# A change to a kernel

A Trainium2 kernel in raw Bass. Each change is traced through the code before it is run; then its result is given, and at the end why.

## The inputs

From the reference program:

~~~python
kernel_name = 'mk_cond_seq_d2_seqx_r8_a44a9b'
~~~

The reference program's inputs, by name, type and shape:

~~~text
x: float32 [16, 128, 128]
cond_1024: float32 [16, 128]
mask_BxS_bk1: bool [16, 128]
L0_cond_norm1_w: float32 [128]
L0_cond_film1_w: float32 [128, 256]
L0_cond_film1_b: float32 [256]
L0_cond_q_w: float32 [128, 128]
L0_cond_q_b: float32 [128]
L0_cond_k_w: float32 [128, 128]
L0_cond_k_b: float32 [128]
L0_cond_v_w: float32 [128, 128]
L0_cond_v_b: float32 [128]
L0_cond_proj_w: float32 [128, 128]
L0_cond_proj_b: float32 [128]
L0_cond_norm2_w: float32 [128]
L0_cond_film2_w: float32 [128, 256]
L0_cond_film2_b: float32 [256]
L0_cond_mlp_w1: float32 [128, 512]
L0_cond_mlp_b1: float32 [512]
L0_cond_mlp_w2: float32 [512, 128]
L0_cond_mlp_b2: float32 [128]
L1_cond_qkv_w: float32 [384, 128]
L1_cond_qkv_b: float32 [384]
L1_cond_proj_w: float32 [128, 128]
L1_cond_proj_b: float32 [128]
L1_cond_fc1_w: float32 [512, 128]
L1_cond_fc1_b: float32 [512]
L1_cond_fc2_w: float32 [128, 512]
L1_cond_fc2_b: float32 [128]
L1_cond_ada_w: float32 [768, 128]
L1_cond_ada_b: float32 [768]
~~~

## The kernel

This version passes the check below. Parts that the changes do not touch are left out, as marked.

~~~python
from contextlib import ExitStack
import concourse.bass as bass
from concourse import mybir
F32 = mybir.dt.float32
F32R = mybir.dt.float32r
BF16 = mybir.dt.bfloat16
I32 = mybir.dt.int32
ALU = mybir.AluOpType
ACT = mybir.ActivationFunctionType
AX = mybir.AxisListType
B, N, C = 16, 128, 128
H, HD = 16, 8
F = 4 * C
FC = F // C
G = 4
EPS = 1e-6
# ... lines 17 to 24 left out
_W = [("cond", B), ("film1", 2 * C), ("cols0", 16), ("film2", 2 * C), ("qt", C), ("kt", C), ("vt", C),
# ... lines 26 to 38 left out
def build(nc, x, weights, rows, mask, gates, out):
    with ExitStack() as ctx:
# ... lines 41 to 46 left out
        xs = sb("xs", [N, B, C])
        xb = sb("xb", [N, B, C])
        agg = sb("agg", [N, G, 2])
        mean = sb("mean", [N, 2, B])
        rstd = sb("rstd", [N, 4, B])
        var_eps = sb("var_eps", [N, 4, B])
        mean_sq = sb("mean_sq", [N, G])
        bn = sb("bn", [N, G, 6])
        bn_c = sb("bn_c", [N, 2, 6])
        square_sum = sb("square_sum", [N, G])
# ... lines 57 to 59 left out
        ident = sb("ident", [128, 128])
        xn = [sb(f"xn{u}", [N, G, C]) for u in range(2)]
        hT = [sb(f"hT{u}", [C, G, N]) for u in range(2)]
        scale = sb("scale", [C, 4, B])
        shift = sb("shift", [C, 4, B])
# ... lines 65 to 79 left out
        hid = [sb(f"hid{u}", [128, FC, G, N]) for u in range(2)]
        gmul = [sb(f"gmul{u}", [N, G, C]) for u in range(2)]
        cond_e = sb("cond_e", [C, B])
        cond_s = sb("cond_s", [C, B])
        cond_r = sb("cond_r", [C, B])
        silu = sb("silu", [C, B])
# ... lines 86 to 110 left out
        gated = [sb(f"gated{u}", [N, C]) for u in range(2)]
        ps = ctx.enter_context(nc.psum_tensor("ps", [128, 8, 512], F32))
        a_products = ps.rearrange("p b n -> p (b n)")[:, 3 * 512 - 129:3 * 512 + 387].rearrange("p (g c) -> p g c", g=G)
        def bank(i):
            return ps[:, i, :].rearrange("p (g n) -> p g n", g=G)
        def w(name, size=C, at=0):
            a = W_AT[name] + at
            return W[:, a:a + size]
        def row(name, size=C, at=0):
            a = R_AT[name] + at
            return R[:, a:a + size]
        def col(name, j):
            return w(name, 1, j)
        COL = {"q_b": 0, "k_b": 1, "v_b": 2, "n1": 3, "n2": 4, "film1": 5, "film2": 7, "mlp_b1": 9}
# ... lines 125 to 131 stand in the diff
            c_S c_max c_NT c_nm c_nms0 c_nms1 c_T c_exp c_PV c_oT c_T2 c_rden c_on c_T3 c_onT c_pr c_at c_ga c_res c_st
            d_var d_pow d_xn d_xb d_T d_h d_M1 d_gelu d_M2 d_gm d_gp d_res d_w2""".split()
        s = {n: sem(n) for n in names}
        PER_GROUP = 2 * G + 2
        def stats_end(k, g):
            n = G * k + g
            return PER_GROUP * (n - 1)
        FILM_BANK = (2, 7)
        K_BANK = (7, 6, 6, 6)
        V_BANK = (4, 6, 6, 6)
        block = ctx.enter_context(nc.Block())
        @block.sync
        def _(sp):
            def load_x(g):
                sp.dma_start(xs[:, G * g:G * g + G], x[:, G * g:G * g + G]).then_inc(s[f"x_in{g}"], 16)
            load_x(0)
            sp.dma_start(W[:, W_AT["qt"]:W_AT["x_end"]], weights[:, W_AT["qt"]:W_AT["x_end"]]).then_inc(s["w_attn0"], 16)
            load_x(1)
            load_x(2)
            sp.dma_start(R[:, :], rows.partition_broadcast(128)).then_inc(s["rows_in"], 16)
            load_x(3)
            for n, (a, b) in enumerate((("ada", "q1"), ("mlp1", "m_end"), ("q1", None))):
                a, b = W_AT[a], W_AT[b] if b else W_ALL
                sp.dma_start(W[:, a:b], weights[:, a:b]).then_inc(s[("w_ada", "w_mlp0", "w_block1")[n]], 16)
            sp.dma_start(mask_i, mask.rearrange("b n -> (b n)").partition_broadcast(128)).then_inc(s["mask_in"], 16)
            zeros = gate[:, B // 2:B].rearrange("n b g c -> n (b g c)")
            sp.wait_ge(s["zero_ok"], 1)
            for to in (q_pad, k_pad):
                sp.dma_start(to[:].rearrange("p t b n -> p t (b n)"), zeros.unsqueeze(1).broadcast_to((128, 4, B * N)))\
                    .then_inc(s["pad_zero"], 16)
            sp.wait_ge(s["pad_zero"], 32)
            sp.wait_ge(s["aug_ok"], 3)
            sp.dma_start(aug_rows.rearrange("k b n -> b k n"), aug[:]).then_inc(s["aug_out"], 16)
            sp.wait_ge(s["gate_ok"], 1)
            sp.dma_start(gates, gate_rows[:].rearrange("b g c -> b (g c)")).then_inc(s["gate_out"], 16)
            sp.wait_ge(s["aug_out"], 16)
            for k, (to, at) in enumerate(((q_pad, MASK_ROW), (k_pad, MASK_ROW), (k_pad, MAX_ROW))):
                sp.dma_start(to[at:128:TILE].rearrange("r t b n -> r t (b n)"),
                             aug_rows[k].rearrange("b n -> (b n)").partition_broadcast(4).unsqueeze(1)
                             .broadcast_to((4, 4, B * N))).then_inc(s["aug_in"], 16)
            sp.wait_ge(s["gate_out"], 16)
            sp.wait_ge(s["maskb_ok"], 1)
            sp.dma_start(gate[:], gates.rearrange("b f -> (b f)").partition_broadcast(128)).then_inc(s["gate_in"], 16)
            def spread(to, of, g, signal):
                sp.dma_start(to[0:128:STEP, :, G * g:G * g + G], of[:]).then_inc(s[signal], 16)
            def spread_q(g):
                sp.wait_ge(s["c_q"], g + 1)
                spread(q_pad, q_sb, g, "c_qs")
            def spread_k(g):
                sp.wait_ge(s["c_k"], g + 1)
                spread(k_pad, k_sb, g, "c_ks")
            def shift(b):
                sp.wait_ge(s["c_nm"], b + 1)
                sp.dma_start(q_pad[MAX_ROW:128:TILE, :, b], nmT[b % 2][:]).then_inc(s["c_nms" + "01"[b % 2]], 16)
            spread_q(0)
            spread_k(0)
            for b in range(B):
                if b and b % G == 0 and b // G + 1 < B // G:
                    spread_q(b // G + 1)
                if b % G == 1 and b // G + 1 < B // G:
                    spread_k(b // G + 1)
# ... lines 193 to 202 stand in the diff
            def transposes(dst, src, signal):
                for j in range(G):
                    ins = nc.tensor.transpose(dst[:, j], src[:, j], ident[:])
                ins.then_inc(signal, 1)
            def warm(n):
                for _ in range(n):
                    mm(ps[:, 3, 0:N], ident[:], ident[:], start=True, stop=True, skip_group_check=True)
            def film(k):
                for j in range(2):
                    ins = mm(ps[:, FILM_BANK[k], B * (2 * k + j):B * (2 * k + j) + B], w(("film1", "film2")[k], C, C * j),
                             w("cond", B), start=True, stop=True, skip_group_check=True)
                ins.then_inc(s["film_mm"], 1)
            def a_first_norm():
                for j in range(G):
                    pe.wait_ge(s[("a_xn", "a_xd")[j % 2]], j // 2 + 1)
                    ins = nc.tensor.transpose(bank(0 if j < 2 else 4)[:, j], xn[0][:, j], ident[:])
                    if j % 2:
                        ins.then_inc(s[("a_TA", "a_T")[j // 2]], 1)
            def a_first_query():
                pe.wait_ge(s["fold_ok"], 1)
                for half in range(2):
                    pe.wait_ge(s[("a_hd", "a_h")[half]], 1)
                    ins = mm(ps[:, 1, 2 * N * half:2 * N * half + 2 * N], key_mat, hT[0][:, 2 * half:2 * half + 2],
                             start=True, stop=True, skip_group_check=True)
                ins.then_inc(s["a_Q"], 1)
            def a_norm(g):
                pe.wait_ge(s["a_xn"], g + 2)
# ... lines 230 to 235 stand in the diff
                pe.wait_ge(s["wvp_ok"], 1)
                if g:
                    pe.wait_ge(s["a_v"], g)
                    pe.wait_ge(s["a_true"], 2 * g)
                for j in js:
                    ins = mm(a_products[:, j], hT[g % 2][:, j], wvp, start=True, stop=True, skip_group_check=True)
                    if j == G - 1:
                        ins.then_inc(s["a_V"], 1)
            def a_scores(g):
                u = g % 2
                pe.wait_ge(s["a_qT"], g + 1)
                for j in range(G):
                    ins = mm(bank(4 + 3 * u)[:, j], qT[u][:, j], hT[u][:, j], start=True, stop=True, skip_group_check=True)
                ins.then_inc(s["a_S"], 1)
            def a_turn(g):
                pe.wait_ge(s["a_exp"], G * (g + 1))
                transposes(bank(5), p0[g % 2], s["a_PT"])
            def a_weighted(g):
# ... lines 254 to 256 left out
                for j in range(G):
                    ins = mm(bank(6)[:, j], pT0[g % 2][:, j], v0[g % 2][:, j, 0:C], start=True, stop=True, skip_group_check=True)
                ins.then_inc(s["a_PV"], 1)
            def m_norm(p, g, t_bank):
                pe.wait_ge(s[p + "xn"], g + 1)
                if g:
                    pe.wait_ge(s[p + "h"], g)
                transposes(bank(t_bank), xn[g % 2], s[p + "T"])
            def b_up(g, fs=range(FC)):
                for f in fs:
                    if f == 0:
                        pe.wait_ge(s["b_h"], g + 1)
                    if g:
                        pe.wait_ge(s["b_gelu"], FC * (g - 1) + f + 1)
                    elif f == 2:
                        pe.wait_ge(s["a_true"], 8)
                        pe.wait_ge(s["a_v"], 4)
                    mm(ps[:, f, :], w("mlp1", C, C * f), hT[g % 2][:], start=True, stop=True).then_inc(s["b_M1"], 1)
            def b_down(g, js=range(G)):
                pe.wait_ge(s["b_gelu"], FC * (g + 1))
                if g:
                    pe.wait_ge(s["b_res"], g)
                for j in js:
                    for f in range(FC):
                        ins = mm(bank(5)[:, j], hid[g % 2][:, f, j], w("mlp2", C, C * f),
# ... lines 282 to 293 stand in the diff
                if n == 5:
                    pe.wait_ge(s["c_oT"], 2 * B)
                elif n > 5:
                    pe.wait_ge(s["d_gelu"], n - 4)
                mm(ps[:, UP_BANK[n], :], w("fc1", C, C * f), hT[g % 2][:], start=True, stop=True)\
                    .then_inc(s["d_M1"], 1)
            def d_down(g, o_bank, js=range(G)):
                pe.wait_ge(s["d_gelu"], FC * (g + 1))
                if g > 1:
                    pe.wait_ge(s["d_gm"], g - 1)
                for j in js:
                    for f in range(FC):
                        ins = mm(bank(o_bank)[:, j], hid[g % 2][:, f, j], w("fc2", C, C * f),
                                 start=(f == 0), stop=(f == FC - 1), skip_group_check=True)
                    if j % 2:
                        ins.then_inc(s["d_M2"], 1)
            def d_last(j, o_bank):
                pe.wait_ge(s["d_w2"], j - 1)
                for f in range(FC):
                    ins = mm(bank(o_bank)[:, j], hid[1][:, f, j], hc[j % 2][:, f], start=(f == 0), stop=(f == FC - 1),
                             skip_group_check=True)
                ins.then_inc(s["d_M2"], 1)
            def turn_x(b):
# ... lines 317 to 321 left out
                nc.tensor.transpose(dst, xc[b % 4][:], ident[:]).then_inc(s["c_Tx"], 1)
# ... lines 323 to 327 left out
            def project_v(g):
                for j in range(G):
                    ins = mm(bank(V_BANK[g])[:, j], hc[g % 2][:, j], w("v1"), start=True, stop=True,
# ... lines 331 to 338 left out
            def heads(held, moved, b, r, t, to):
                some = slice(TILE * r, TILE * r + TILE)
                return mm(bank(to)[:, t], held[some, t, b], moved[some, t, b], start=True, stop=True, skip_group_check=True)
# ... lines 342 to 384 left out
            def turn_maxima(b):
                pe.wait_ge(s["c_max"], 4 * b + 4)
                nc.tensor.transpose(ps[0:16, 6 if b else 7, 3 * N:4 * N], nm[b % 2][:], ident[:]).then_inc(s["c_NT"], 1)
# ... lines 388 to 396 left out
            def back_a(b):
# ... lines 398 to 402 left out
                for e in range(2):
                    ins = nc.tensor.transpose(ps[:, 6, 128 * e:128 * e + 128], oT[b % 2][:, e], ident[:])
                ins.then_inc(s["c_T2"], 1)
            def back_b(b):
                pe.wait_ge(s["c_on"], b + 1)
                if b > 1:
                    pe.wait_ge(s["c_at"], b - 1)
                nc.tensor.transpose(ps[:, 7, N:2 * N], on[b % 2][:].rearrange("n h d -> n (h d)"), ident[:]).then_inc(s["c_T3"], 1)
            def back_c(b):
                pe.wait_ge(s["c_onT"], b + 1)
                mm(ps[:, 7, 0:C], onT[b % 2][:], w("proj1"), start=True, stop=True).then_inc(s["c_pr"], 1)
            def between(b):
                g = b - 1
                if g % G < 3 and g != 2 and g // G + 1 < B // G:
                    pe.wait_ge(s[("c_q", "c_k", "c_v")[g % G]], g // G + 2)
                if b == 13:
# ... lines 419 to 424 stand in the diff
                if b >= 5:
                    back_b(b - 5)
                if b + LEAD < B:
                    pe.wait_ge(s["c_h"], b + LEAD)
                    if b in (2, 3):
                        second_value(b - 2)
                    turn_x(b + LEAD)
                if b >= 6:
                    back_c(b - 6)
            def behind(b):
                if b >= 3:
                    pe.wait_ge(s["c_v"], max(2, (b - 3) // G + 1))
                    pe.wait_ge(s["c_h"], min(b + LEAD + 1, B))
                    if b >= 5:
                        pe.wait_ge(s["c_onT"], b - 4)
                    if b >= 6:
                        pe.wait_ge(s["c_at"], b - 5)
# ... lines 442 to 448 stand in the diff
                if g < B // G and b % G < 3 and b != 2:
                    if b:
                        pe.wait_ge(s["c_nm"], b)
                    if b >= 4:
                        pe.wait_ge(s["c_on"], b - 3)
                    (project_q, project_k, project_v)[b % G](g)
            pe.wait_ge(s["ident_ok"], 2)
            warm(10)
            pe.wait_ge(s["w_film"], 16)
            film(0)
            warm(2)
            pe.wait_ge(s["w_attn0"], 16)
            pe.wait_ge(s["qcol_ok"], 1)
            at = 2 * N
            for lhs, rhs, size in ((w("qt"), col("cols0", COL["k_b"]), 1), (w("qt"), w("kt"), C),
                                   (w("kt"), col("cols0", COL["q_b"]), 1), (qcol[:], col("cols0", COL["k_b"]), 1)):
                ins = mm(ps[:, 6, at:at + size], lhs, rhs, start=True, stop=True, skip_group_check=True)
                at += size
# ... lines 467 to 470 left out
            mm(ps[:, 5, 0:C], w("vt"), w("proj"), start=True, stop=True, skip_group_check=True).then_inc(s["wvp_mm"], 1)
            pe.wait_ge(s["bcol_ok"], 1)
            pe.wait_ge(s["fold_ok"], 1)
            mm(ps[:, 6, 0:C], bcol[:], w("proj"), start=True, stop=True, skip_group_check=True).then_inc(s["wvp_mm"], 1)
# ... lines 475 to 478 left out
            a_value(0, range(2, G))
            for g in range(4):
                a_scores(g)
                if g == 1:
                    pe.wait_ge(s["bias_ok"], 1)
                if g:
                    a_weighted(g - 1)
                if g < 3:
                    a_query(g + 1)
                    a_value(g + 1)
                    if g < 2:
                        a_norm(g + 2)
                    a_turn(g)
# ... lines 492 to 499 stand in the diff
            pe.wait_ge(s["silu_ok"], 1)
            for n, j in enumerate((1, 4, 0, 3)):
                ins = mm(ps[:, 7, B * n:B * n + B], w("ada", C, C * j), silu[:], start=(n == 0), stop=True,
                         skip_group_check=True)
            for n, j in enumerate((2, 5)):
                mm(ps[0:B, 7, C * n + C:C * n + 2 * C], silu[:], w("ada", C, C * j), start=False, stop=True,
                   skip_group_check=True)
            pe.wait_ge(s["w_block1"], 16)
            pe.wait_ge(s["bcol_ok"], 2)
            mm(ps[:, 7, 3 * C:4 * C], bcol1[:], w("proj1"), start=False, stop=True, skip_group_check=True)\
                .then_inc(s["ada_mm"], 1)
            b_down(0)
            b_up(1, range(2))
            m_norm("b_", 2, 4)
            b_up(1, range(2, FC))
            b_up(2)
# ... lines 516 to 521 left out
            pe.wait_ge(s["pbias_ok"], 1)
            project_k(0)
            b_up(3)
            project_v(0)
            pe.wait_ge(s["aug_in"], 3 * 16)
            pe.wait_ge(s["c_k"], 1)
            pe.wait_ge(s["b_gelu"], FC * 4)
# ... lines 529 to 539 left out
            pe.wait_ge(s["c_nm"], 1)
# ... lines 541 to 543 left out
            for b in range(2, B):
# ... lines 545 to 548 left out
                if b in (12, 13):
                    pe.wait_ge(s["c_nm"], b)
                    pe.wait_ge(s["c_on"], b - 3)
                    pe.wait_ge(s["d_xn"], 1)
                    for j in range(2 * (b - 12), 2 * (b - 12) + 2):
                        ins = nc.tensor.transpose(bank(6)[:, j], xn[0][:, j], ident[:])
                    ins.then_inc(s["d_T" if b == 13 else "d_turned"], 1)
# ... lines 556 to 596 left out
            for f in range(1, FC):
                d_up(1, f)
            d_down(0, 5)
            for f in range(FC):
# ... lines 601 to 604 left out
            for f in range(FC):
# ... lines 606 to 612 left out
        def _(act):
# ... lines 614 to 618 left out
            for j in range(2, G):
                a(gtmp[:, j], xs[:, j], ACT.Square, accum_out=first_sum[:, j - 2:j - 1]).then_inc(s["a_sq0"], 1)
            act.wait_ge(s["w_film"], 16)
            a(cond_e[:], w("cond", B), ACT.Exp, scale=-1.0).then_inc(s["silu_e"], 1)
            act.wait_ge(s["ident_ok"], 2)
            a(bcol[:], ident[:], ACT.Identity, bias=col("cols0", COL["v_b"]), scale=0.0).then_inc(s["bcol_ok"], 1)
            def affine(p, g, k, src, js=range(G)):
                act.wait_ge(s[p + "T"], g + 1)
                for j in js:
                    b = G * g + j
                    ins = a(hT[g % 2][:, j], src[:, j], ACT.Identity, bias=shift[:, k, b:b + 1],
                            scale=scale[:, k, b:b + 1])
                ins.then_inc(s[p + "h"], 1)
            def a_q(g):
                act.wait_ge(s["a_Q"], g + 1)
                a(qT[g % 2], bank(1), ACT.Identity, bias=query_key).then_inc(s["a_qT"], 1)
# ... lines 635 to 637 left out
            def a_exp(g):
                u = g % 2
                act.wait_ge(s["a_true"], 2 * g + 2)
                for j in range(G):
                    a(p0[u][:, j], bank(4 + 3 * u)[:, j], ACT.Exp, bias=emax[:, u, j:j + 1],
                      accum_out=aden[:, u, j:j + 1]).then_inc(s["a_exp"], 1)
            act.wait_ge(s["x_in1"], 16)
            act.wait_ge(s["a_sq0"], 2)
            for j in range(G):
                a(gtmp[:, j], xs[:, G + j], ACT.Square, accum_out=square_sum[:, j:j + 1]).then_inc(s["a_sq"], 1)
            act.wait_ge(s["fold_mm"], 1)
            a(folded[:, C:2 * C + 3], ps[:, 6, 2 * N:3 * N + 3], ACT.Copy, scale=C ** -0.5).then_inc(s["fold_ok"], 1)
            act.wait_ge(s["film_ok"], 1)
            affine("a_", 0, 0, bank(4), range(2, G))
            act.wait_ge(s["wvp_mm"], 1)
            a(wvp[:, 0:C], ps[:, 5, 0:C], ACT.Copy).then_inc(s["wvp_ok"], 1)
            act.wait_ge(s["a_pow"], 2)
            for j in range(2, G):
# ... lines 656 to 662 stand in the diff
                if g < 3:
                    a_q(g + 1)
                if g < 2:
                    affine("a_", g + 2, 0, bank(0))
                if g < 3:
                    a_v(g + 1)
                if g == 2:
                    affine("b_", 0, 1, bank(4))
            def b_gelus(g, fs=range(FC)):
                for f in fs:
                    act.wait_ge(s["b_M1"], FC * g + f + 1)
                    if g > 1:
                        act.wait_ge(s["b_M2"], g - 1)
                    a(hid[g % 2][:, f], bank(f), ACT.Gelu, bias=col("cols0", COL["mlp_b1"] + f)).then_inc(s["b_gelu"], 1)
            b_gelus(0)
            affine("b_", 1, 1, bank(4))
            b_gelus(1, range(2))
            affine("b_", 2, 1, bank(4))
            b_gelus(1, range(2, FC))
            b_gelus(2)
            affine("b_", 3, 1, bank(4))
            def front_h(b):
                act.wait_ge(s["c_Tx"], {0: G, G: LEAD + 1}.get(b, b + 1))
                act.wait_ge(s["ada_ok"], 1)
                src = ps[:, 6, N * (b % G):N * (b % G) + N] if b < LEAD + 1 else ps[:, 7, 2 * N:3 * N]
                a(hc[b // G % 2][:, b % G], src, ACT.Identity, bias=shift[:, 2, b:b + 1],
                  scale=scale[:, 2, b:b + 1]).then_inc(s["c_h"], 1)
            def front_k(g):
# ... lines 691 to 693 left out
                a(k_sb[:], bank(K_BANK[g]), ACT.Identity, bias=col("cols1", COL1["k_b"])).then_inc(s["c_k"], 1)
# ... lines 695 to 707 left out
            def weights_of(b, r, of):
                act.wait_ge(s["c_T"], 2 * b + (1 if b < B - 2 and r > 1 or r == 2 else 2))
                a(pT[b % 2][:, r], bank(of), ACT.Exp, scale=HD ** -0.5).then_inc(s["c_exp"], 1)
# ... lines 711 to 726 left out
            def step(b):
# ... lines 728 to 748 left out
                elif b % G == 2 and b > 2 and b // G + 1 < B // G:
                    front_v(b // G + 1)
            def d_gelu(g, f):
                n = FC * g + f
# ... lines 753 to 755 left out
                a(hid[g % 2][:, f], bank(UP_BANK[n]), ACT.Gelu_apprx_tanh, bias=col("cols1", COL1["fc1"] + f))\
# ... lines 757 to 761 left out
            act.wait_ge(s["c_vinit"], 2)
# ... lines 763 to 767 left out
            for b in range(1, B):
                step(b)
                if b in (12, 13):
                    act.wait_ge(s["d_T" if b == 13 else "d_turned"], 1)
                    for j in range(2 * (b - 12), 2 * (b - 12) + 2):
                        ins = a(hT[0][:, j], bank(6)[:, j], ACT.Identity, bias=shift[:, 3, j:j + 1],
                                scale=scale[:, 3, j:j + 1])
                    ins.then_inc(s["d_h" if b == 13 else "d_half"], 1)
# ... lines 776 to 782 left out
            turned_o(B - 4)
            projected(B - 5)
            a(spare[:], spare[:], ACT.Gelu_apprx_tanh)
            turned_o(B - 3)
            projected(B - 4)
            d_gelu(0, 0)
            d_gelu(0, 1)
            turned_o(B - 2)
            projected(B - 3)
            d_gelu(0, 2)
            turned_o(B - 1)
            projected(B - 2)
            d_gelu(0, 3)
            projected(B - 1)
# ... lines 797 to 802 stand in the diff
            v.memset(half[:], -0.5).then_inc(s["half_ok"], 1)
            v.memset(spare[:], 0.0).then_inc(s["spare_ok"], 1)
            def batch_statistics(k, g, js):
                base = stats_end(k, g) - PER_GROUP
                if base:
                    dve.wait_ge(s["stats_ok"], base)
                for j in js:
                    v.bn_stats(bn[:, j], xs[:, G * g + j]).then_inc(s["stats_ok"], 1)
            def statistics(k, g):
                batch_statistics(k, g, range(G))
                moments(k, g)
            def moments(k, g):
                ok = s["stats_ok"]
                base = stats_end(k, g) - PER_GROUP
                for j in range(G):
                    dve.wait_ge(ok, base + j + 1)
# ... lines 819 to 825 stand in the diff
                        .then_inc(ok, 1)
                else:
                    v.tensor_copy(mean[:, 0, G * g:G * g + G], agg[:, :, 0]).then_inc(ok, 1)
                    v.tensor_scalar(ve, agg[:, :, 1], EPS, None, ALU.add).then_inc(ok, 1)
            def d_norm(g):
                dve.wait_ge(s["d_pow"], g + 1)
                if g > 1:
                    dve.wait_ge(s["d_T"], g - 1)
                for j in range(G):
                    b = G * g + j
                    ins = v.tensor_scalar(xn[g % 2][:, j], xs[:, b], stat[:, b, 0:1], rstd[:, 3, b:b + 1],
                                          ALU.subtract, ALU.mult)
                ins.then_inc(s["d_xn"], 1)
            def film(k):
                dve.wait_ge(s["film_mm"], k + 1)
                c, n = (("film1", "n1"), ("film2", "n2"))[k]
                v.tensor_scalar(scale[:, k, :], ps[:, FILM_BANK[k], 2 * B * k:2 * B * k + B], col("cols0", COL[c]), 1.0,
                                ALU.add, ALU.add).then_inc(s["film_one"], 1)
                v.tensor_scalar(shift[:, k, :], ps[:, FILM_BANK[k], 2 * B * k + B:2 * B * k + 2 * B],
                                col("cols0", COL[c] + 1), None, ALU.add).then_inc(s["film_one"], 1)
                dve.wait_ge(s["film_one"], 2 * k + 2)
                v.tensor_scalar(scale[:, k, :], scale[:, k, :], col("cols0", COL[n]), None, ALU.mult)\
                    .then_inc(s["film_ok"], 1)
            dve.wait_ge(s["x_in0"], 16)
            for j in range(2):
                v.bn_stats(bn[:, j], xs[:, j]).then_inc(s["a_first"], 1)
            for j in range(2):
                dve.wait_ge(s["a_first"], j + 1)
                v.bn_aggr(agg[:, j], bn[:, j]).then_inc(s["a_first"], 1)
            dve.wait_ge(s["a_first"], 4)
            v.tensor_tensor(mean_sq[:, 0:2], agg[:, 0:2, 0], agg[:, 0:2, 0], ALU.mult).then_inc(s["a_first"], 1)
            dve.wait_ge(s["a_first"], 5)
            v.scalar_tensor_tensor(out=var_eps[:, 0, 0:2], in0=agg[:, 0:2, 1], scalar=EPS, in1=mean_sq[:, 0:2],
                                   op0=ALU.add, op1=ALU.add).then_inc(s["a_first"], 1)
            film(0)
            dve.wait_ge(s["a_pow"], 1)
            for j in (1, 3):
                v.tensor_scalar(xn[0][:, j], xs[:, j], rstd[:, 0, j:j + 1], None, ALU.mult).then_inc(s["a_xd"], 1)
            dve.wait_ge(s["a_TA"], 1)
            dve.wait_ge(s["film_ok"], 1)
            for j in range(2):
                ins = v.tensor_scalar(hT[0][:, j], bank(0)[:, j], scale[:, 0, j:j + 1], shift[:, 0, j:j + 1],
                                      ALU.mult, ALU.add)
            ins.then_inc(s["a_hd"], 1)
            dve.wait_ge(s["x_in2"], 16)
            statistics(0, 2)
            dve.wait_ge(s["wvp_mm"], 2)
# ... lines 873 to 884 stand in the diff
                v.tensor_reduce(amax[:, u, :], bank(4 + 3 * u), AX.X, ALU.max, negate=True).then_inc(s["a_max"], 1)
                dve.wait_ge(s["a_max"], g + 1)
                dve.wait_ge(s["a_v"], g + 1)
                row_term = a_products[:, :, C]
                v.scalar_tensor_tensor(out=amax[:, u, :], in0=amax[:, u, :], scalar=query_bias, in1=row_term,
                                       op0=ALU.subtract, op1=ALU.subtract).then_inc(s["a_true"], 1)
                dve.wait_ge(s["a_true"], 2 * g + 1)
                v.scalar_tensor_tensor(out=emax[:, u, :], in0=amax[:, u, :], scalar=query_bias, in1=row_term,
                                       op0=ALU.add, op1=ALU.add).then_inc(s["a_true"], 1)
            def a_turn(g):
                dve.wait_ge(s["a_PT"], g + 1)
                v.tensor_copy(pT0[g % 2][:], bank(5)).then_inc(s["a_pT"], 1)
            def a_residual(g):
                u = g % 2
                dve.wait_ge(s["a_exp"], G * (g + 1))
                v.reciprocal(arden[:, u, :], aden[:, u, :]).then_inc(s["a_rden"], 1)
                dve.wait_ge(s["a_rden"], g + 1)
                dve.wait_ge(s["a_xb"], g + 1)
                dve.wait_ge(s["a_PV"], g + 1)
                for j in range(G):
                    b = G * g + j
                    v.scalar_tensor_tensor(out=xs[:, b], in0=bank(6)[:, j], scalar=arden[:, u, j:j + 1], in1=xb[:, b],
                                           op0=ALU.mult, op1=ALU.add).then_inc(s["a_res"], 1)
# ... lines 908 to 913 stand in the diff
                a_residual(g - 1)
                dve.wait_ge(s["a_res"], G * g)
                batch_statistics(1, g - 1, range(G))
                a_turn(g)
                moments(1, g - 1)
            a_residual(3)
            dve.wait_ge(s["a_res"], 4 * G)
            statistics(1, 3)
            def b_residual(g):
                b = G * g
                dve.wait_ge(s["b_M2"], g + 1)
                dve.wait_ge(s["b_xb"], g + 1)
                n = 3 if g == 3 else G
                v.tensor_tensor(xs[:, b:b + n], bank(5)[:, 0:n], xb[:, b:b + n], ALU.add).then_inc(s["b_res"], 1)
                dve.wait_ge(s["b_res"], g + 1)
            def last_residual():
                dve.wait_ge(s["b_M2"], 5)
                v.tensor_tensor(xs[:, B - 1], ps[:, 6, 0:C], xb[:, B - 1], ALU.add).then_inc(s["b_res"], 1)
                dve.wait_ge(s["b_res"], 5)
            def d_residual(g, j, n):
# ... lines 934 to 936 left out
                o = bank(DOWN_BANK[g % 2])[:, rows]
                v.tensor_tensor(gmul[g % 2][:, rows], o, gate[:, b:b + n, 1, :], ALU.mult).then_inc(s["d_gm"], 1)
                dve.wait_ge(s["d_gm"], g + 1 + j // 2)
                dve.wait_ge(s["d_xb"], g + 1)
                v.tensor_tensor(xs[:, b:b + n], gmul[g % 2][:, rows], xb[:, b:b + n], ALU.add).then_inc(s["d_res"], 1)
            dve.wait_ge(s["ada_mm"], 1)
            for n, j in enumerate((1, 4, 0, 3)):
                dst = scale[:, 2 + n, :] if n < 2 else shift[:, n, :]
                ins = v.tensor_scalar(dst, ps[:, 7, B * n:B * n + B], col("cols1", COL1["ada"] + j),
                                      1.0 if n < 2 else 0.0, ALU.add, ALU.add)
            ins.then_inc(s["ada_ok"], 1)
            v.tensor_tensor(gate_rows[:].rearrange("b g c -> b (g c)"), ps[0:B, 7, C:3 * C], row("gate_b", 2 * C)[0:B, :],
                            ALU.add).then_inc(s["gate_ok"], 1)
            v.tensor_tensor(pbias1[:], ps[:, 7, 3 * C:4 * C], row("proj1_b"), ALU.add).then_inc(s["pbias_ok"], 1)
            b_residual(0)
            statistics(2, 0)
            def front_q(g):
                dve.wait_ge(s["c_Q"], g + 1)
                dve.wait_ge(s["maskb_ok"], 1)
                if g:
                    dve.wait_ge(s["c_qs"], 16 * g)
                v.scalar_tensor_tensor(out=q_sb[:], in0=bank(6), scalar=col("cols1", COL1["q_b"]),
                                       in1=mask_b[:, G * g:G * g + G], op0=ALU.add, op1=ALU.mult).then_inc(s["c_q"], 1)
            def maximum(b, r, of):
                dve.wait_ge(s["c_S"], 2 * b + 1 + r // 2)
                v.tensor_reduce(nm[b % 2][:, 4 * r:4 * r + 4], bank(of), AX.X, ALU.max, negate=True).then_inc(s["c_max"], 1)
            def turned_max(b):
                dve.wait_ge(s["c_NT"], b + 1)
                v.tensor_copy(nmT[b % 2][:], ps[0:16, 6 if b else 7, 3 * N:4 * N]).then_inc(s["c_nm"], 1)
            def normalise(b):
                o = ps[:, 6, 0:256].rearrange("n (h z) -> n h z", z=16)
                dve.wait_ge(s["c_T2"], b + 1)
                v.reciprocal(rden[b % 2][:], o[:, :, HD]).then_inc(s["c_rden"], 1)
                dve.wait_ge(s["c_rden"], b + 1)
                v.tensor_tensor(on[b % 2][:], o[:, :, 0:HD], rden[b % 2][:].unsqueeze(2).broadcast_to((N, 16, HD)), ALU.mult)\
                    .then_inc(s["c_on"], 1)
            def next_statistics(b):
                dve.wait_ge(s["c_res"], b + 1)
                v.bn_stats(bn_c[:, b % 2], xs[:, b]).then_inc(s["c_st"], 1)
# ... lines 976 to 995 left out
            def d_affine(g, of):
                dve.wait_ge(s["d_T"], g + 1)
                for j in range(G):
                    b = G * g + j
                    ins = v.tensor_scalar(hT[g % 2][:, j], bank(of)[:, j], scale[:, 3, b:b + 1], shift[:, 3, b:b + 1],
                                          ALU.mult, ALU.add)
# ... lines 1002 to 1014 left out
            for b in range(2, B):
# ... lines 1016 to 1018 left out
                elif b == 3:
# ... lines 1020 to 1043 left out
            for j in (2, 3):
# ... lines 1045 to 1047 left out
                v.tensor_tensor(xs[:, b], bank(6 if j == 2 else 2)[:, j], xb[:, b], ALU.add).then_inc(s["d_res"], 1)
        @block.gpsimd
        def _(pool):
            p = nc.gpsimd
            p.memset(ident[:], 0.0).then_inc(s["ident_ok"], 1)
            pool.wait_ge(s["ident_ok"], 1)
            p.affine_select(out=ident[:], in_=ident[:], compare_op=ALU.not_equal, fill=1.0, base=0,
                            pattern=[[-1, 128]], channel_multiplier=1).then_inc(s["ident_ok"], 1)
            p.memset(aug[:, 2, :], 1.0).then_inc(s["aug_ok"], 1)
            p.memset(gate[:, B // 2:B].rearrange("n b g c -> n (b g c)"), 0.0).then_inc(s["zero_ok"], 1)
            def root(k, g, signal):
                if k == 0 and g == 0:
                    pool.wait_ge(s["a_sq0"], 2)
                    p.tensor_scalar(var_eps[:, 0, 2:G], first_sum[:], 1.0 / C, EPS, ALU.mult, ALU.add).then_inc(s["a_ms0"], 1)
                    pool.wait_ge(s["a_ms0"], 1)
                    pool.wait_ge(s["a_first"], 6)
                elif k == 0 and g == 1:
# ... lines 1065 to 1070 stand in the diff
                    pool.wait_ge(s["c_st"], 2 * G * (g + 1))
                    p.tensor_scalar(var_eps[:, k, G * g:G * g + G], stat[:, G * g:G * g + G, 1], 1.0, EPS, ALU.mult, ALU.add)\
                        .then_inc(s["d_var"], 1)
                    pool.wait_ge(s["d_var"], g + 1)
                pool.wait_ge(s["half_ok"], 1)
                p.tensor_tensor(rstd[:, k, G * g:G * g + G], var_eps[:, k, G * g:G * g + G], half[:, 0:G], ALU.pow)\
                    .then_inc(signal, 1)
            def bias_add(g, bias, signal):
                b = G * g
                p.tensor_tensor(xb[:, b:b + G], xs[:, b:b + G], bias.unsqueeze(1).broadcast_to((N, G, C)), ALU.add)\
                    .then_inc(signal, 1)
            def norm(k, g, p_, js=range(G)):
                root(k, g, s[p_ + "pow"])
                pool.wait_ge(s[p_ + "pow"], g + 1)
                if g > 1:
                    pool.wait_ge(s[p_ + "T"], g - 1)
                elif k == 1:
                    pool.wait_ge(s["a_T"], g + 3)
                for j in js:
                    b = G * g + j
                    ins = p.tensor_scalar(xn[g % 2][:, j], xs[:, b], rstd[:, k, b:b + 1], 0.0, ALU.mult, ALU.add)
                ins.then_inc(s[p_ + "xn"], 1)
            pool.wait_ge(s["ident_ok"], 2)
            pool.wait_ge(s["w_film"], 16)
            p.tensor_scalar(qcol[:], ident[:], 0.0, col("cols0", COL["q_b"]), ALU.mult, ALU.add).then_inc(s["qcol_ok"], 1)
            root(0, 0, s["a_pow"])
            pool.wait_ge(s["a_pow"], 1)
            for j in (0, 2):
                p.tensor_scalar(xn[0][:, j], xs[:, j], rstd[:, 0, j:j + 1], 0.0, ALU.mult, ALU.add).then_inc(s["a_xn"], 1)
            norm(0, 1, "a_", range(2))
            norm(0, 2, "a_")
            pool.wait_ge(s["bias_ok"], 1)
            bias_add(0, bias_a[:], s["a_xb"])
            norm(0, 3, "a_")
# ... lines 1105 to 1113 left out
            p.tensor_scalar(bcol1[:], ident[:], 0.0, col("cols1", COL1["v_b"]), ALU.mult, ALU.add).then_inc(s["bcol_ok"], 1)
            pool.wait_ge(s["mask_rin"], 16)
            p.tensor_scalar(aug[:, 0, :], mask_ri[:], 1.0, 0.0, ALU.mult, ALU.add).then_inc(s["aug_ok"], 1)
            p.tensor_scalar(aug[:, 1, :], mask_ri[:], -MASKED, MASKED, ALU.mult, ALU.add).then_inc(s["aug_ok"], 1)
# ... lines 1118 to 1120 left out
            p.tensor_scalar(mask_b[:].rearrange("p b n -> p (b n)"), mask_i, 1.0, 0.0,
                            ALU.mult, ALU.add).then_inc(s["maskb_ok"], 1)
# ... lines 1123 to 1126 left out
            def clear_v():
                for u in range(2):
                    p.memset(vx[u][:].rearrange("n b z -> n (b z)"), 0.0).then_inc(s["c_vzero"], 1)
                for u, t in enumerate(vx):
                    pool.wait_ge(s["c_vzero"], u + 1)
# ... lines 1132 to 1134 left out
                    ins.then_inc(s["c_vinit"], 1)
            def front_x(b):
# ... lines 1137 to 1139 left out
                p.tensor_scalar(xc[b % 4][:], xs[:, b], mean[:, 0, b:b + 1], rstd[:, 2, b:b + 1], ALU.subtract, ALU.mult)\
                    .then_inc(s["c_xc"], 1)
            def prepare(b):
                p.tensor_tensor(gtmp[:, b % 2], gate[:, b, 0, :], pbias1[:], ALU.mult).then_inc(s["c_gp"], 1)
                pool.wait_ge(s["c_gp"], b + 1)
                p.tensor_tensor(xb[:, b], xs[:, b], gtmp[:, b % 2], ALU.add).then_inc(s["c_xb"], 1)
            def residual(b):
                pool.wait_ge(s["c_at"], b + 1)
                p.tensor_tensor(gated[b % 2][:], attn[b % 2][:], gate[:, b, 0, :], ALU.mult).then_inc(s["c_ga"], 1)
                pool.wait_ge(s["c_ga"], b + 1)
                pool.wait_ge(s["c_xb"], b + 1)
                p.tensor_tensor(xs[:, b], gated[b % 2][:], xb[:, b], ALU.add).then_inc(s["c_res"], 1)
# ... lines 1152 to 1158 left out
            pool.wait_ge(s["pbias_ok"], 1)
            def d_bias(g):
                b = G * g
                pool.wait_ge(s["c_res"], b + G)
                p.tensor_tensor(gtmp[:], gate[:, b:b + G, 1, :], row("fc2_b").unsqueeze(1).broadcast_to((N, G, C)),
                                ALU.mult).then_inc(s["d_gp"], 1)
                pool.wait_ge(s["d_gp"], g + 1)
                p.tensor_tensor(xb[:, b:b + G], xs[:, b:b + G], gtmp[:], ALU.add).then_inc(s["d_xb"], 1)
                pool.wait_ge(s["d_xb"], g + 1)
            def first_norm(g):
                pool.wait_ge(s["d_pow"], g + 1)
                for j in range(G):
                    b = G * g + j
                    ins = p.tensor_scalar(xn[g][:, j], xs[:, b], stat[:, b, 0:1], rstd[:, 3, b:b + 1], ALU.subtract, ALU.mult)
                ins.then_inc(s["d_xn"], 1)
            for b in range(B):
# ... lines 1175 to 1185 left out
                elif b == 12:
                    pool.wait_ge(s["c_xb"], b + 1)
                    d_bias(0)
                elif b in (13, 14):
                    pool.wait_ge(s["c_V"], G - 1)
                    p.tensor_tensor(hc[(b + 1) % 2][:], w("fc2", F).rearrange("p (f c) -> p f c", f=FC),
                                    gate[:, b + 1, 1, :].unsqueeze(1).broadcast_to((128, FC, C)), ALU.mult).then_inc(s["d_w2"], 1)
                elif b == 15:
# ... lines 1194 to 1206 left out
def kernel(**inputs):
# ... lines 1208 to 1218 left out
    packed = {
        "cond": a["cond_1024"].T, "film1": l0["film1_w"], "film2": l0["film2_w"],
# ... lines 1221 to 1223 left out
        "mlp2": l0["mlp_w2"].reshape(FC, 128, C).transpose(1, 0, 2).reshape(128, F),
# ... lines 1225 to 1228 left out
        "fc2": l1["fc2_w"].T.reshape(FC, 128, C).transpose(1, 0, 2).reshape(128, F),
    }
    ada_b = l1["ada_b"].reshape(6, C)
    in_map = {
        "x": np.ascontiguousarray(a["x"].transpose(1, 0, 2)),
        "weights": np.ascontiguousarray(np.concatenate([packed[n] for n, size in _W if size], axis=1)),
# ... lines 1235 to 1245 left out
~~~

## The check

Each version is built for the chip and then run in the instruction-level simulator with its race detector on. The run must end, and the outputs must be finite and agree with the reference within bounds. A version can fail by a data race, a semaphore race, a deadlock, NaN or inf, wrong values, a read of memory that it has not written, or a refusal by the build. The simulator fills memory that was never written with NaN and refuses most reads of bytes that still belong to an earlier tile.

## Change 1, to the kernel above

~~~diff
--- before.py
+++ after.py
@@ -125,7 +125,7 @@
         COL1 = {"ada": 0, "v_b": 6, "fc1": 7, "q_b": 11, "k_b": 12}
         names = """x_in0 x_in1 x_in2 x_in3 w_film w_film2 w_attn0 w_ada w_mlp0 w_block1 rows_in mask_in mask_rin gate_out gate_in y_out
             ident_ok half_ok spare_ok stats_ok fold_mm fold_ok qcol_ok a_xa a_true a_first a_TA a_sq0 a_ms0 a_sq a_ms a_xd a_hd film_mm film_one film_ok silu_e silu_one silu_ok
-            ada_mm ada_ok gate_ok  wvp_mm wvp_ok bias_ok bcol_ok pbias_ok zero_ok pad_zero aug_ok aug_out aug_in maskb_ok c_vinit c_vzero d_half d_turned
+            ada_mm ada_ok gate_ok  wvp_mm wvp_ok bias_ok bcol_ok pbias_ok zero_ok pad_zero aug_ok aug_out aug_in maskb_ok c_vinit c_vzero a_ms1 d_half d_turned
             a_pow a_xn a_xb a_T a_h a_Q a_K a_V a_qT a_kT a_v a_S a_max a_exp a_PT a_pT a_PV a_rden a_res
             b_pow b_xn b_xb b_T b_h b_M1 b_gelu b_M2 b_res
             c_pow c_xb c_gp c_xc c_Tx c_h c_Q c_K c_V c_q c_k c_v c_qs c_ks c_vh
@@ -193,10 +193,12 @@
                 shift(b)
                 if b == 0:
                     spread_q(1)
-            for n, (b, size) in enumerate(((0, G), (G, G), (2 * G, G), (3 * G, 2), (B - 2, 1), (B - 1, 1))):
+            for n, (b, size) in enumerate(((0, G), (G, G), (2 * G, G), (3 * G, 2), (B - 2, 1))):
                 sp.wait_ge(s["d_res"], n + 1)
                 sp.dma_start(out[:, b:b + size], xs[:, b:b + size]).then_inc(s["y_out"], 16)
-            sp.wait_ge(s["y_out"], 6 * 16)
+            sp.wait_ge(s["d_res"], 6)
+            sp.dma_start(out[0:N // 2, B - 1:B], xs[0:N // 2, B - 1:B]).then_inc(s["y_out"], 16)
+            sp.wait_ge(s["y_out"], 7 * 16)
         @block.tensor
         def _(pe):
             mm = nc.tensor.matmul
@@ -230,6 +232,8 @@
                 transposes(bank(0), xn[g % 2], s["a_T"])
             def a_query(g):
                 pe.wait_ge(s["a_h"], g + 1)
+                if g == 1:
+                    pe.wait_ge(s["a_hd"], 2)
                 pe.wait_ge(s["a_qT"], g)
                 mm(ps[:, 1, :], key_mat, hT[g % 2][:], start=True, stop=True).then_inc(s["a_Q"], 1)
             def a_value(g, js=range(G)):
@@ -282,12 +286,12 @@
                                  start=(f == 0), stop=(f == FC - 1), skip_group_check=True)
                     if j == (2 if g == 3 else G - 1):
                         ins.then_inc(s["b_M2"], 1)
-            def b_down_last():
-                pe.wait_ge(s["c_nm"], 2)
-                for f in range(FC):
+            def b_down_last(fs):
+                for f in fs:
                     ins = mm(ps[:, 6, 0:C], hid[1][:, f, G - 1], w("mlp2", C, C * f),
                              start=(f == 0), stop=(f == FC - 1), skip_group_check=True)
-                ins.then_inc(s["b_M2"], 1)
+                if f == FC - 1:
+                    ins.then_inc(s["b_M2"], 1)
             def d_up(g, f):
                 n = FC * g + f
                 pe.wait_ge(s["d_h"], g + 1)
@@ -419,6 +423,8 @@
                     pe.wait_ge(s["d_half"], 1)
                 elif b == 14:
                     pe.wait_ge(s["d_h"], 1)
+                if b == 2:
+                    b_down_last(range(1))
                 if b >= 4:
                     back_a(b - 4)
                 turn_maxima(b - 1)
@@ -442,7 +448,8 @@
                     pe.wait_ge(s["c_exp"], 4 * (b - 2))
                     weighted(b - 3, 7)
                 if b == 2:
-                    b_down_last()
+                    pe.wait_ge(s["c_nm"], 2)
+                    b_down_last(range(1, FC))
                 project(b)
             def project(b):
                 g = b // G + 1
@@ -492,8 +499,9 @@
                 if g == 2:
                     m_norm("b_", 0, 4)
             pe.wait_ge(s["w_mlp0"], 16)
-            b_up(0)
+            b_up(0, range(FC - 1))
             a_turn(3)
+            b_up(0, range(FC - 1, FC))
             m_norm("b_", 1, 4)
             a_weighted(3)
             pe.wait_ge(s["w_ada"], 16)
@@ -656,7 +664,7 @@
                 ins = a(xn[1][:, j], xs[:, G + j], ACT.Copy, scale=rstd[:, 0, G + j:G + j + 1])
             ins.then_inc(s["a_xa"], 1)
             a_q(0)
-            affine("a_", 1, 0, bank(0))
+            affine("a_", 1, 0, bank(0), range(2))
             a_v(0)
             for g in range(4):
                 a_exp(g)
@@ -797,6 +805,8 @@
             for g in range(1, 4):
                 for f in range(FC):
                     d_gelu(g, f)
+            act.wait_ge(s["d_res"], 6)
+            act.dma_start(out[N // 2:N, B - 1:B], xs[N // 2:N, B - 1:B]).then_inc(s["y_out"], 16)
         @block.vector
         def _(dve):
             v = nc.vector
@@ -819,7 +829,9 @@
                     v.bn_aggr(agg[:, j], bn[:, j]).then_inc(ok, 1)
                 ve = var_eps[:, k, G * g:G * g + G]
                 dve.wait_ge(ok, base + 2 * G)
-                if k < 2:
+                if k == 1:
+                    v.tensor_tensor(mean_sq[:], agg[:, :, 0], agg[:, :, 0], ALU.mult).then_inc(ok, 1)
+                elif k == 0:
                     v.tensor_tensor(mean_sq[:], agg[:, :, 0], agg[:, :, 0], ALU.mult).then_inc(ok, 1)
                     dve.wait_ge(ok, base + 2 * G + 1)
                     v.scalar_tensor_tensor(out=ve, in0=agg[:, :, 1], scalar=EPS, in1=mean_sq[:], op0=ALU.add, op1=ALU.add)\
@@ -873,12 +885,11 @@
             dve.wait_ge(s["rows_in"], 16)
             v.tensor_tensor(bias_a[:], ps[:, 6, 0:C], row("proj_b"), ALU.add).then_inc(s["bias_ok"], 1)
             film(1)
-            dve.wait_ge(s["silu_e"], 1)
-            v.tensor_scalar(cond_s[:], cond_e[:], 1.0, None, ALU.add).then_inc(s["silu_one"], 1)
-            dve.wait_ge(s["silu_one"], 1)
-            v.reciprocal(cond_r[:], cond_s[:]).then_inc(s["silu_one"], 1)
-            dve.wait_ge(s["silu_one"], 2)
-            v.tensor_tensor(silu[:], w("cond", B), cond_r[:], ALU.mult).then_inc(s["silu_ok"], 1)
+            dve.wait_ge(s["a_T"], 2)
+            for j in range(2, G):
+                ins = v.tensor_scalar(hT[1][:, j], bank(0)[:, j], scale[:, 0, G + j:G + j + 1], shift[:, 0, G + j:G + j + 1],
+                                      ALU.mult, ALU.add)
+            ins.then_inc(s["a_hd"], 1)
             def a_max(g):
                 u = g % 2
                 dve.wait_ge(s["a_S"], g + 1)
@@ -908,6 +919,12 @@
             a_max(0)
             dve.wait_ge(s["x_in3"], 16)
             statistics(0, 3)
+            dve.wait_ge(s["silu_e"], 1)
+            v.tensor_scalar(cond_s[:], cond_e[:], 1.0, None, ALU.add).then_inc(s["silu_one"], 1)
+            dve.wait_ge(s["silu_one"], 1)
+            v.reciprocal(cond_r[:], cond_s[:]).then_inc(s["silu_one"], 1)
+            dve.wait_ge(s["silu_one"], 2)
+            v.tensor_tensor(silu[:], w("cond", B), cond_r[:], ALU.mult).then_inc(s["silu_ok"], 1)
             a_turn(0)
             for g in range(1, 4):
                 a_max(g)
@@ -1065,6 +1082,13 @@
                     pool.wait_ge(s["a_sq"], G)
                     p.tensor_scalar(var_eps[:, 0, G:2 * G], square_sum[:], 1.0 / C, EPS, ALU.mult, ALU.add).then_inc(s["a_ms"], 1)
                     pool.wait_ge(s["a_ms"], 1)
+                elif k == 1:
+                    pool.wait_ge(s["stats_ok"], stats_end(k, g) - 1)
+                    p.tensor_tensor(square_sum[:], agg[:, :, 1], mean_sq[:], ALU.add).then_inc(s["a_ms1"], 1)
+                    pool.wait_ge(s["a_ms1"], g + 1)
+                    p.tensor_scalar(var_eps[:, k, G * g:G * g + G], square_sum[:], 1.0, EPS, ALU.mult, ALU.add)\
+                        .then_inc(s["stats_ok"], 1)
+                    pool.wait_ge(s["stats_ok"], stats_end(k, g))
                 elif k < 3:
                     pool.wait_ge(s["stats_ok"], stats_end(k, g))
                 else:
~~~

### Trace

1. Hunks in order.
 - Names: semaphore `a_ms1` added.
 - SP tail: five output DMAs, then `out[0:64, B-1]`; final wait `7 * 16`.
 - `a_query(1)`: extra wait `a_hd >= 2`.
 - `b_down_last(fs)`: loses its `c_nm` wait; signals `b_M2` only at f = 3. `between(2)` runs f = 0 before `turn_maxima(1)`; `behind(2)` waits `c_nm >= 2` and runs f = 1..3. PSUM bank 6, columns 0:128.
 - `b_up(0)`: f = 3 moved behind `a_turn(3)`. Banks 0..3 and 5.
 - ACT: `affine("a_", 1, ...)` covers j = 0,1 only.
 - ACT tail: DMA of `out[64:128, B-1]` on `y_out`.
 - `moments`: k = 1 ends at `mean_sq`; `var_eps` is left to Pool.
 - DVE: silu block moved behind `statistics(0, 3)`; in its place `hT[1][:, 2:4]` is read from bank 0 and signals `a_hd`.
 - Pool `root`: k = 1 branch using `square_sum`, `mean_sq`, `agg`, `a_ms1`, `stats_ok`.

2. Output tail. SP waits `d_res` 1..5, then 6. ACT waits `d_res >= 6` before its half. The partitions 0..63 and 64..127 are disjoint. Increments on `y_out` are 5 + 1 + 1 = 7 DMAs, 112 in all, matching `7 * 16`. Only the full total is waited for, so sharing one semaphore between the two issuing queues is harmless.

3. `stats_ok`. `PER_GROUP` is 10. For k = 1, g = 0 the end is 30 and the base 20. DVE adds 4 (`bn_stats`), 4 (`bn_aggr`), 1 (`mean_sq`), giving 29. Pool waits for `stats_end - 1` = 29, adds in `square_sum`, waits `a_ms1 >= 1`, writes `var_eps`, giving 30. Can DVE push the count to 30 first? `batch_statistics(1, 1)` waits `base` = 30 before its first increment, so no. Middle group g = 2: base 40, DVE to 49, Pool to 50. Last, g = 3: 59, then 60; `statistics(2, 0)` has base 60 and waits for it. No wait can be met by another increment.

4. Are `agg` and `mean_sq` overwritten while Pool reads them? The next `bn_aggr` stands behind the wait for the previous end, and Pool's last increment comes after `a_ms1` has confirmed the add. `square_sum` was last written by ACT, and `root(0, 1)` waited `a_sq >= G` and then `a_ms`. All these are SBUF operands, legal for Pool. The value is var + mean² + EPS, as before.

5. Does the DVE wait on Pool close a cycle? `root(1, g)` precedes the wait on `b_T` in `norm(1, g)`. `root(1, 3)` needs `norm(1, 2)` finished, so `b_T >= 1`, which comes from `m_norm("b_", 0, 4)` in PE's g = 2 trip and needs only `b_xn` 1 and earlier work. `statistics(2, 0)` comes later on DVE. Lines 1105-1113, the order of Pool's calls, are left out; the printed waits form no cycle.

6. `hT[1]`. ACT writes j = 0,1 and signals `a_h`; DVE writes j = 2,3 with `scale`/`shift` at G + j = 6, 7 and brings `a_hd` to 2. PE waits for both in `a_query(1)`, before `a_value(1)`, `a_scores(1)` and `a_norm(2)`, which rewrites bank 0. DVE's scale is complete: it waited `film_ok >= 1`. RAW and WAR close there.

7. The same hunk, by PSUM bank: ACT `affine` reads `bank(0)[:, 0:2]` behind `a_T >= 2`; DVE reads `bank(0)[:, 2:4]` behind `a_T >= 2`. Does anything order these reads? No semaphore goes from one to the other before `a_query(1)`. The Trainium skill's PSUM page says that a ScalarE read and a VectorE read of one bank and quadrant at the same time collide, even at disjoint columns. This is a possible bank conflict, dependent on time: ACT first does `a_q(0)`, DVE first does `film(1)`. There is no conflict in the sense of changed bytes, as both only read. It stays open as a risk.

8. Silu move. PE waits `silu_ok` after the whole attention loop; DVE reaches the block after `a_max(0)` and `statistics(0, 3)`. Neither needs silu. Its three internal waits moved with it.

9. `b_up(0)` split. f = 2 still waits `a_true >= 8` and `a_v >= 4`, and f = 3 follows it on PE, so bank 3, where `a_products` lies, is free. `a_turn(3)` needs `a_exp` 16, which ACT produces before `b_gelus(0)`. `b_M1` still counts 1..4 in f order. Closed.

10. `b_down_last`. In `between(2)` f = 0 runs with `start=True`, `stop=False` into `ps[:, 6, 0:C]`, on all four quadrants. Could an earlier reader of bank 6 still be active? `between(2)` has waited `c_k >= 2` (b = 2, g = 1), so `front_k(1)` with `K_BANK[1]` = 6 has finished. The `turn_x` readers depend on left-out lines.

11. What lies between f = 0 and f = 1? The next call is `turn_maxima(1)`: `nc.tensor.transpose(ps[0:16, 6 if b else 7, 3 * N:4 * N], ...)`, with b = 1, so bank 6, partitions 0..15, columns 384..511. The columns are disjoint from 0:128, but do the written-bits survive? A PE transpose is a matmul writing a complete result, and `first_mm` on it clears the bits of the whole 2 KiB bank in every quadrant it touches, as the PSUM page of the Trainium skill states. The output touches quadrant 0, so the bits of partitions 0..31 in bank 6 are cleared, those of columns 0:128 included. The data stays.

12. Then `behind(2)` runs f = 1 with `start=False`. On partitions 32..127 the bits are set, so it adds to f = 0. On partitions 0..31 the bits are clear, so it overwrites: the f = 0 product is lost. f = 2 and f = 3 add to that. In the former version all four matmuls ran back to back after the transpose, so the group was never broken.

13. Who consumes it? `last_residual` waits `b_M2 >= 5` and adds `ps[:, 6, 0:C]` to `xb[:, B - 1]`. Rows 0..31 of batch 15 miss one quarter of the hidden sum of the first MLP. That error passes through block 1 into the output rows and, by the keys and values, into the other rows of batch 15. Values are finite. `c_nm >= 2` keeps the DVE read of bank 6 apart from f = 1, but does nothing for the bits. `skip_group_check=True` on these matmuls leaves the broken group unrefused as far as the lines show.

14. Weighing. The lost partial sum follows from PE program order on every schedule. The two-reader overlap in bank 0 (step 7) would be met earlier, but only if the reads coincide and read against read is reported. Semaphore counts, the output split and the Pool statistics close. The forecast is finite but wrong values in batch 15, with a bank conflict as the second possibility.

Verdict before the run: it gives wrong values (chance of passing: 8 in 100).

### Result

The version failed with a data race.

~~~text
PsumBankConflict: PSUM bank conflict (core 0): Activation READ(ps) and the earlier DVE READ(ps) both use PSUM bank 0, partitions 0-31, and nothing orders them: the earlier instruction is DVE instruction #31 and engine Activation is only synchronized with DVE instructions through #15.
Prior Instruction I-2355 : DVE TensorScalarPtr out=[dt.float32@hT1_set+384:[[512, 128], [1, 128]]] in=[dt.float32@ps_set+384:[[4096, 128], [1, 128]], dt.float32@scale_set+7:[[64, 128], [1, 1]], dt.float32@shift_set+7:[[64, 128], [1, 1]]] op0=AluOpType.mult reverse0=False op1=AluOpType.add reverse1=False apply_transpose=False is_tensor_scalar_addr=False is_scalar_tensor_tensor=False is_tensor_tensor_scan=False negate_second_output=False  update:S[a_hd]++1
Current Instruction I-1810 : ACT Activation wait:S[a_T]>=2 out=[dt.float32@hT1_set:[[512, 128], [1, 128]]] in=[dt.float32@ps_set:[[4096, 128], [1, 128]], dt.float32@shift_set+4:[[64, 128], [1, 1]], dt.float32@scale_set+4:[[64, 128], [1, 1]], 0] func=ActivationFunctionType.Identity 
~~~

## Trying a fix

Step 7: Activation I-1810 and DVE I-2355 read PSUM bank 0, partitions 0-31, unordered. DVE needs `a_h >= 2`, whose producers need nothing later on DVE. Steps 11-12 find a second fault: `b_down_last(range(1))` precedes the transpose that clears its written-bits; that placement must go.

~~~diff
--- before.py
+++ after.py
@@ -424,6 +424,4 @@
                 elif b == 14:
                     pe.wait_ge(s["d_h"], 1)
-                if b == 2:
-                    b_down_last(range(1))
                 if b >= 4:
                     back_a(b - 4)
@@ -450,5 +448,5 @@
                 if b == 2:
                     pe.wait_ge(s["c_nm"], 2)
-                    b_down_last(range(1, FC))
+                    b_down_last(range(FC))
                 project(b)
             def project(b):
@@ -887,4 +885,5 @@
             film(1)
             dve.wait_ge(s["a_T"], 2)
+            dve.wait_ge(s["a_h"], 2)
             for j in range(2, G):
                 ins = v.tensor_scalar(hT[1][:, j], bank(0)[:, j], scale[:, 0, G + j:G + j + 1], shift[:, 0, G + j:G + j + 1],
~~~

ACT brings `a_h` to 2 only after its two bank 0 reads, so the DVE reads follow them. ACT's `a_q(0)` needs only the first `a_hd`, so no printed cycle forms; the third `a_h` lies behind `a_query(1)`. The four `b_down_last` products again form one unbroken group behind `c_nm >= 2`. The remaining risk is a conflict hidden by this one or resting on left-out lines; passing is likely. Chance of passing: 87 in 100.

The patched version passed the check.

The run confirms that the patched version passes; it was not run on a chip. The new wait cures the bank 0 fault, giving up the overlap of the two engines' reads. A wait for `a_hd >= 2` before ScalarE's `affine("a_", 1, ...)` would order the same pair the other way round; no run tried it. The early f = 0 matmul is given up too; no run tested that hunk alone. The argument that no cycle forms rests partly on left-out lines; the passing run met no deadlock.

## Why change 1 failed

The deciding rule is on the PSUM page of the Trainium skill, and the check enforces it: two engines may not access one bank and quadrant together, disjoint columns and read against read included. Before the change ScalarE alone read all four j of group 1, so its own queue kept the reads apart.

For the second fault, found in the trace but shown by no run, the rule is that of the written-bits. A transpose that carries `first_mm` clears them over the whole bank in the quadrants it touches, so it may not stand inside an open accumulation group there. That this fp32 transpose carries it is taken from steps 11 and 12; the printed lines do not show the flag. Before the change all four matmuls ran together behind the transpose and `c_nm >= 2`.

A chip is exposed to the first fault too: when the reads coincide, the page gives `PSUM_COLLISION`, status 1004 and mostly wrong data for the readers.

The trace in hindsight. Step 7 reached the exact pair, then weakened it: "There is no conflict in the sense of changed bytes, as both only read." The page it cited says that colliding reads return wrong data. It also called the fault "dependent on time". The check asks whether anything orders the pair, and step 7 had already found that nothing does before `a_query(1)`. Step 14 then ranked the later fault first because its arithmetic held on every schedule, although bank 0 is met much earlier.

Step 9 puts `a_products` in bank 3. The slice from `3 * 512 - 129` covers flat columns 1407 to 1922, so it spans banks 2 and 3; the waits at `f == 2` come before both are written.

The fault of steps 11 to 13 follows from the page's rule on written-bits, but the failing run reports only the bank conflict, and no run shows the wrong values. The patched version does not have it: `b_down_last(range(FC))` runs all four matmuls together after `turn_maxima(1)`.

To carry over. When two engines access PSUM, reads included, look for semaphores that order one access after the other, or keep the two in different banks or different quadrants; a wait on a shared producer does not order them against each other, and an unordered pair on one bank and quadrant is already a failure of this check.
